# A change to a kernel

A Trainium2 kernel in raw Bass for eight cores. Each change is traced through the code before it is run; then its result is given, and at the end why.

## The inputs

From the reference program:

~~~python
kernel_name = 'mk_recurrent_d1_jaxref_1024_8783a4'
~~~

The reference program's inputs, by name, type and shape, before any split over the cores:

~~~text
L0_attn_x: float32 [8, 4096, 1024]
L0_attn_decay_logit: float32 [1024]
L0_attn_W: float32 [1024, 1024]
L0_attn_b: float32 [1024]
L0_attn_conv_w: float32 [1024, 1, 5]
L0_attn_conv_b: float32 [1024]
L0_ffn_cn_w1: float32 [1024, 1024]
L0_ffn_cn_b1: float32 [1024]
L0_ffn_cn_w2: float32 [1024, 512]
L0_ffn_cn_b2: float32 [512]
L0_ffn_cn_w3: float32 [512, 256]
L0_ffn_cn_b3: float32 [256]
L0_ffn_cn_w4: float32 [256, 1]
L0_ffn_cn_b4: float32 [1]
L0_ffn_gc_w1: float32 [1024, 512]
L0_ffn_gc_b1: float32 [512]
L0_ffn_gc_w2: float32 [512, 256]
L0_ffn_gc_b2: float32 [256]
L0_ffn_gc_w3: float32 [256, 1]
L0_ffn_gc_b3: float32 [1]
L0_ffn_adaptive_range: float32 [1]
~~~

## The kernel

This version passes the check below. Parts that the changes do not touch are left out, as marked.

~~~python
import numpy as np
from contextlib import ExitStack
import concourse.bass as bass
import concourse.mybir as mybir
from concourse.bass_utils import run_bass_kernel_spmd
F32 = mybir.dt.float32
BF16 = mybir.dt.bfloat16
AF = mybir.ActivationFunctionType
ALU = mybir.AluOpType
AX = mybir.AxisListType
P = 128
D = 1024
NCH = D // P
T = 4096
TT = 256
NT = T // TT
NB = T // P
EPS = 1e-5
N_CORES = 8
GROUPS = [(0,), (1,), (2, 3), (4, 5), (6, 7), (8, 9), (10, 11), (12, 13), (14,), (15,)]
def group_of(i):
    return [i in g for g in GROUPS].index(True)
SV_DL = 0
SV_BATT = 8
SV_CONVB = 16
# ... lines 26 to 30 left out
SV_CW = 44
SV_W4 = 84
SV_G3 = 86
SV = 88
def build_nc():
    nc = bass.Bass("TRN2", target_bir_lowering=False)
    xt = nc.dram_tensor("x_t", [NT, P, NCH * TT], F32, kind="ExternalInput").ap()
    xr_h = nc.dram_tensor("x_n", [NT, P, 2 * D], F32, kind="ExternalInput").ap()
    wts_h = nc.dram_tensor("w_ret_t", [4, P, 2 * D], F32, kind="ExternalInput").ap()
    w1_h = nc.dram_tensor("cn_w1", [P, NCH, D], F32, kind="ExternalInput").ap()
    w2_h = nc.dram_tensor("cn_w2", [P, NCH, 512], F32, kind="ExternalInput").ap()
    w3_h = nc.dram_tensor("cn_w3", [P, 4, 256], F32, kind="ExternalInput").ap()
    g1_h = nc.dram_tensor("gc_w1", [P, NCH, 512], F32, kind="ExternalInput").ap()
    g2_h = nc.dram_tensor("gc_w2", [P, 4, 256], F32, kind="ExternalInput").ap()
    sv_h = nc.dram_tensor("svec", [P, SV], F32, kind="ExternalInput").ap()
    sr_h = nc.dram_tensor("srow", [1, 4], F32, kind="ExternalInput").ap()
    yt = nc.dram_tensor("y_t", [NT, P, NCH * TT], F32, kind="ExternalOutput").ap()
    scr = nc.dram_tensor("scr_stats", [NB * 2 * P], F32, kind="Internal").ap()
    uses = [0] * 8
    slot = {}
    held = [None] * 8
    def place(key, bank):
        slot[key] = (bank, uses[bank], held[bank])
        uses[bank] += 1
        held[bank] = key
    held[6] = ("z", 0)
    place(("mr", 0), 4)
    place(("mr", 1), 5)
    for j in range(4):
        place(("u", 0, j), (2 * j) % 6)
        place(("v", 0, j), (2 * j + 1) % 6)
    place(("l2", 0, 0, 0), 2)
    place(("l2", 0, 0, 1), 3)
    place(("l3", 0, 0), 4)
    place(("l4", 0, 0), 5)
    for d in range(4):
        place(("a", 0, d), d)
    place("gz", 4)
    place("g1", 5)
    place("g2", 6)
    place("g3", 7)
    for k in range(NT):
        if k > 0:
            place(("a", k, 1), 1)
            place(("a", k, 2), 5)
            place(("a", k, 3), 6)
        place(("l2", k, 1, 0), 2)
        place(("l2", k, 1, 1), 3)
        place(("l3", k, 1), 4)
        place(("l4", k, 1), 7)
        if k + 1 < NT:
            for j in range(4):
                place(("u", k + 1, j), 2 * j)
                place(("v", k + 1, j), 2 * j + 1)
        if k + 1 < NT:
            place(("l2", k + 1, 0, 0), 0)
            place(("l2", k + 1, 0, 1), 2)
        place(("l2", k, 2, 0), 1)
        place(("l2", k, 2, 1), 3)
        if k + 1 < NT:
            place(("l3", k + 1, 0), 4)
        place(("l3", k, 2), 5)
        if k + 1 < NT:
            place(("l4", k + 1, 0), 6)
            place(("a", k + 1, 0), 0)
        place(("l4", k, 2), 7)
    with ExitStack() as ctx:
        e_ = ctx.enter_context
        def sb(name, shape, dt):
            return e_(nc.sbuf_tensor(name, shape, dt))
        def sem(name):
            return e_(nc.semaphore(name))
        wtsb = sb("wtsb", [P, NCH, D], BF16)
        w1b = sb("w1b", [P, NCH, D], BF16)
        wy = sb("wy", [P, 4, D], BF16)
# ... lines 106 to 122 left out
        ones_f = sb("ones_f", [P, P], F32)
# ... lines 124 to 133 left out
        MR = sb("MR", [P, 512], F32)
        xn = [sb(f"xn{i}", [P, NCH * TT], F32) for i in range(3)]
# ... lines 136 to 138 left out
        Us = sb("Us", [P, NCH, TT], F32)
        Vs = sb("Vs", [P, NCH, TT], F32)
# ... lines 141 to 143 left out
        pre = sb("pre", [P, 4, 2, TT], F32)
        tk = [sb(f"tk{i}", [P, TT], F32) for i in range(3)]
        kt = [sb(f"kt{i}", [P, TT], F32) for i in range(2)]
        al2 = sb("al2", [P, TT], F32)
        be2 = sb("be2", [P, TT], F32)
        al3, be3 = kt
        sv_ = [sb(f"sret{i}", [P, NCH * TT], F32) for i in range(2)]
        Zb = sb("Zb", [P, NCH * TT], F32)
        Ss = sb("Ss", [P, NCH * TT], F32)
        xsum = sb("xsum", [P, 4, TT], BF16)
        xr = [sb(f"xr{i}", [P, NCH * TT], F32) for i in range(2)]
        pb = [e_(nc.psum_tensor(f"pb{i}", [P, 512], F32)) for i in range(8)]
        gw1b = sv_[1][:].bitcast(BF16).rearrange("p (c m) -> p c m", c=NCH)
        ring = [xr[0], xr[1], Zb, Ss, xn[2]]
        z_sb = scanb[:, 0, :]
        spread = scanb[:].rearrange("p c t -> p (c t)")
        ident = Us[:, 0, 0:P]
        def ct(t):
            return t[:].rearrange("p (c t) -> p c t", c=NCH)
        def bl(t):
            return t[:].rearrange("p (b f) -> p b f", b=2)
        def by_tile(t):
            return t[:].rearrange("p (t b) -> p t b", b=2)
        def shared(k):
            return pre[:].rearrange("p a b t -> p (a b) t") if k == 0 else ct(Ss)
        s_small = sem("s_small")
        s_w1 = sem("s_w1")
        s_w2 = sem("s_w2")
        s_w3 = sem("s_w3")
        s_g1 = sem("s_g1")
        s_g2 = sem("s_g2")
        s_wst = [sem(f"s_wst{i}") for i in range(2)]
        s_rl = [sem(f"s_rl{i}") for i in range(5)]
# ... lines 177 to 184 left out
        s_full = [sem(f"s_full{i}") for i in range(8)]
# ... lines 186 to 189 left out
        s_wy = sem("s_wy")
# ... lines 191 to 203 left out
        s_xn = sem("s_xn")
# ... lines 205 to 207 left out
        s_car = sem("s_car")
        s_sv = sem("s_sv")
        s_xs = sem("s_xs")
        s_sh = sem("s_sh")
        s_snap = sem("s_snap")
        s_ku = sem("s_ku")
        s_uv = sem("s_uv")
        s_h1 = [sem(f"s_h1_{i}") for i in range(3)]
        s_h2 = [sem(f"s_h2_{i}") for i in range(3)]
        s_h3 = [sem(f"s_h3_{i}") for i in range(3)]
        s_tk = [sem(f"s_tk{i}") for i in range(3)]
        s_kd = sem("s_kd")
        s_pm = sem("s_pm")
        s_pre = sem("s_pre")
        s_ev = sem("s_ev")
# ... lines 223 to 228 left out
        def emptied(key):
# ... lines 230 to 233 left out
            kind, k = key[0], key[1]
            if kind == "z":
                return s_gd, 1
            if kind == "mr":
                return s_xn, k + 1
            if kind == "u":
                return s_ku, 4 * k + key[2] + 1
            if kind == "v":
                return s_uv, 4 * k + key[2] + 1
            if kind == "l2":
                return s_h2[key[2]], 4 * k + 2 * key[3] + 2
            if kind == "l3":
                return s_h3[key[2]], 2 * k + 2
            if kind == "l4":
                return s_tk[key[2]], k + 1
            return s_ev, 4 * k + key[2] + 1
        @block.sync
        def _(sync):
            sync.dma_start(out=svec[:], in_=sv_h).then_inc(s_small, 16)
            sync.dma_start(out=srb[:], in_=sr_h.broadcast_to([P, 4])).then_inc(s_small, 16)
            def ring_load(i):
                if i >= 5:
                    sync.wait_ge(s_z, i - 4)
                sync.dma_start(out=ring[i % 5][:], in_=xr_h[i]).then_inc(s_rl[i % 5], 16)
            def x_load(k):
                sync.dma_start(out=xn[k % 3][:], in_=xt[k]).then_inc(s_x[k % 3], 16)
            def w_load(i):
                if i >= 2:
                    sync.wait_ge(s_wc, i - 1)
                sync.dma_start(out=sv_[i % 2][:], in_=wts_h[i]).then_inc(s_wst[i % 2], 16)
            def mr_load(k):
                if k >= 3:
                    sync.wait_ge(s_xn, k)
                sync.wait_ge(s_scr, 128)
                sync.dma_start(
                    out=MR[:], in_=scr[k * 512:(k + 1) * 512].partition_broadcast(P)).then_inc(s_mr, 16)
            def mean_spread(k):
                sync.wait_ge(s_mr, 16 * (k - 1))
                sync.dma_start(out=ct(xn[k % 3]), in_=MR[:, 0:TT].unsqueeze(1).broadcast_to([P, NCH, TT])
                               ).then_inc(s_nm[k % 3], 16)
# ... lines 274 to 290 left out
            for h in range(2):
                sync.wait_ge(s_mrT, h + 1)
                dst = scr[h * 4096:(h + 1) * 4096].rearrange("(j i q) -> i j q", i=4, q=32)
                for i in range(4):
                    sync.dma_start(out=dst[i], in_=mrT[h][32 * i:32 * i + 32, :]).then_inc(s_scr, 16)
            mr_load(2)
            for k in range(NT):
                if k + 2 < NT:
                    if k == 0:
                        sync.wait_ge(s_z, 15)
                    else:
                        sync.wait_ge(s_out3, k)
                    mean_spread(k + 2)
                if k + 3 < NT:
                    mr_load(k + 3)
                if k == NT - 1:
                    sync.wait_ge(s_out3, NT - 2)
                    sync.dma_start(out=xn[(NT - 3) % 3][:], in_=xt[NT - 1]).then_inc(s_xl, 16)
                if k >= 1:
                    sync.wait_ge(s_xa[(k - 1) % 2], 16 * ((k - 1) // 2 + 1))
                    sync.dma_start(out=yt[k - 1], in_=xr[(k - 1) % 2][:]).then_inc(s_out[(k - 1) % 2], 16)
            for h in range(2):
                sync.wait_ge(s_fin, NT + h)
                sync.dma_start(
                    out=yt[NT - 1].rearrange("p (g h f) -> p g h f", g=2, h=2)[:, :, h, :],
                    in_=xr[(NT - 1) % 2][:].rearrange("p (g h f) -> p g h f", g=2, h=2)[:, :, h, :]
                ).then_inc(s_out[(NT - 1) % 2], 16)
            sync.wait_ge(s_out[0], 16 * (NT // 2))
            sync.wait_ge(s_out[1], 16 * (NT // 2 + 1))
        @block.gpsimd
        def _(pool):
            pool.dma_start(out=w1b[:], in_=w1_h).then_inc(s_w1, 16)
            pool.memset(ident, 1.0).then_inc(s_id, 1)
            pool.wait_ge(s_id, 1)
# ... lines 325 to 334 left out
            def halo(k):
                if k + 1 < NT:
                    pool.wait_ge(s_xn, k + 2)
                    pool.tensor_copy(out=xnb[k % 2][:, :, TT + 2:TT + 4], in_=ct(xn[(k + 1) % 3])[:, :, 0:2])
                    if k >= 1:
                        pool.wait_ge(s_ev, 4 * k)
                    pool.tensor_copy(out=xnb[(k + 1) % 2][:, :, 0:2],
                                     in_=ct(xn[k % 3])[:, :, TT - 2:TT]).then_inc(s_halo, 1)
                else:
                    pool.wait_ge(s_ev, 4 * (k - 1))
                    pool.memset(xnb[k % 2][:, :, TT + 2:TT + 4], 0.0).then_inc(s_halo, 1)
            def add_x(k):
                pool.wait_ge(s_nm[k % 3], 16 * ((k - 2) // 3 + 1))
                pool.dma_start(out=xn[k % 3][:], in_=xt[k], accum_op=ALU.add).then_inc(s_xc[k % 3], 16)
            def add_residual(k):
                pool.wait_ge(s_fin, k + 1)
                pool.dma_start(out=xr[k % 2][:], in_=xt[k], accum_op=ALU.add).then_inc(s_xa[k % 2], 16)
            pool.memset(xnb[0][:, :, 0:2], 0.0)
            pool.wait_ge(s_r, 2)
# ... lines 354 to 368 left out
        def _(act):
            act.wait_ge(s_small, 32)
            act.activation(out=a_t[:], in_=svec[:, SV_DL:SV_DL + 8], func=AF.Tanh, scale=0.5).then_inc(s_at, 1)
            def filled(key):
                b, before, _ = slot[key]
                act.wait_ge(s_full[b], before + 1)
                return pb[b]
            def root(g):
                a, b = 2 * GROUPS[g][0], 2 * GROUPS[g][-1] + 2
                act.wait_ge(s_ve, g + 1)
                act.activation(out=sd[:, a:b], in_=sd[:, a:b], func=AF.Sqrt).then_inc(s_sq, 1)
            def cast_x(k):
                act.wait_ge(s_xn, k + 1)
                act.activation(out=xnb[k % 2][:, :, 2:TT + 2], in_=ct(xn[k % 3]), func=AF.Copy).then_inc(s_cast, 1)
            def cast_scan(k):
                act.wait_ge(s_scan, k + 1)
                act.activation(out=svb[:], in_=scanb[:], func=AF.Copy).then_inc(s_sv, 1)
            def gelu_u(k, j):
                bank = filled(("u", k, j))
                for m in (0, 1):
                    act.activation(out=h1[1][:, 2 * j + m, :], in_=bank[:, m * TT:(m + 1) * TT], func=AF.Gelu,
                                   bias=svec[:, SV_B1 + 2 * j + m:SV_B1 + 2 * j + m + 1]).then_inc(s_h1[0], 1)
            def snap(k, j):
                act.wait_ge(s_sh, 4 * k + j + 1)
                if k >= 2:
                    act.wait_ge(s_uv, 4 * (k - 1) + j + 1)
                bank = pb[slot[("u", k, j)][0]]
                act.activation(out=shared(k)[:, 2 * j:2 * j + 2, :], in_=bank[:].rearrange("p (c t) -> p c t", c=2),
                               func=AF.Copy).then_inc(s_snap, 1)
            def keep_u(k, j):
                bank = filled(("u", k, j))
                if k >= 1:
                    act.wait_ge(s_pm, 8 * (k - 1) + 4 + j + 1)
                act.activation(out=Us[:, 2 * j:2 * j + 2, :], in_=bank[:].rearrange("p (c t) -> p c t", c=2),
                               func=AF.Copy).then_inc(s_ku, 1)
            def gelu_pre(k, c, j):
                n = 8 * k + 4 * (c - 1) + j
                act.wait_ge(s_pre, n + 1)
                for m in (0, 1):
                    act.activation(out=h1[0][:, 2 * j + m, :], in_=pre[:, n % 4, m, :], func=AF.Gelu,
                                   bias=svec[:, SV_B1 + 2 * j + m:SV_B1 + 2 * j + m + 1]).then_inc(s_h1[c], 1)
            def gelu2(k, c, d):
                bank = filled(("l2", k, c, d))
                for m in (0, 1):
                    e = 2 * d + m
                    act.activation(out=h2[c == 0][:, e, :], in_=bank[:, m * TT:(m + 1) * TT], func=AF.Gelu,
                                   bias=svec[:, SV_B2 + e:SV_B2 + e + 1]).then_inc(s_h2[c], 1)
            def gelu3(k, c):
                bank = filled(("l3", k, c))
                for m in (0, 1):
                    act.activation(out=h3[c == 0][:, m, :], in_=bank[:, m * TT:(m + 1) * TT], func=AF.Gelu,
                                   bias=svec[:, SV_B3 + m:SV_B3 + m + 1]).then_inc(s_h3[c], 1)
            def tanh_k(k, c):
                bank = filled(("l4", k, c))
                act.activation(out=tk[c][:], in_=bank[:, 0:TT], func=AF.Tanh, scale=0.5,
                               bias=half_b[:, 0:1]).then_inc(s_tk[c], 1)
            def evict(k, d):
                bank = filled(("a", k, d))
                if d == 0 and k >= 2:
                    act.wait_ge(s_fin, k - 1)
                for m in (0, 1):
                    e = 2 * d + m
                    a = act.activation(out=ct(sv_[k % 2])[:, e, :], in_=bank[:, m * TT:(m + 1) * TT],
                                       func=AF.Identity, bias=bsum[:, e:e + 1])
                a.then_inc(s_ev, 1)
            def tanh_out(k):
                act.wait_ge(s_out3, k + 1)
                act.activation(out=Zb[:], in_=Zb[:], func=AF.Silu).then_inc(s_tg, 1)
            act.wait_ge(s_set, 1)
            root(0)
# ... lines 439 to 529 left out
        def _(dve):
# ... lines 531 to 544 left out
            def settle(inst):
                inst.then_inc(s_kd, 1)
                n_kd[0] += 1
                dve.wait_ge(s_kd, n_kd[0])
            def stats(g):
                for i in GROUPS[g]:
                    dve.wait_ge(s_rl[i % 5], 16 * (i // 5 + 1))
                    for b in range(2):
                        for h in range(2):
                            n = dve.bn_stats(out=bnst[:, 2 * (i % 2) + b, h, :],
                                             in_=bl(ring[i % 5])[:, b, h * 512:(h + 1) * 512])
                n.then_inc(s_bn, 1)
                dve.wait_ge(s_bn, g + 1)
                for i in GROUPS[g]:
                    for b in range(2):
                        n = dve.bn_aggr(out=stat[:, i, :, b], in_=bnst[:, 2 * (i % 2) + b, :, :])
                n.then_inc(s_ag, 1)
                dve.wait_ge(s_ag, g + 1)
                a, b = GROUPS[g][0], GROUPS[g][-1] + 1
                dve.tensor_scalar(out=by_tile(sd)[:, a:b, :], in0=stat[:, a:b, 1, :], scalar1=float(EPS),
                                  scalar2=None, op0=ALU.add).then_inc(s_ve, 1)
            def inverse(g):
                a, b = GROUPS[g][0], GROUPS[g][-1] + 1
                dve.wait_ge(s_sq, g + 1)
                dve.reciprocal(out=stat[:, a:b, 1, :], in_=by_tile(sd)[:, a:b, :]).then_inc(s_r, 1)
            def turn(h):
                dve.wait_ge(s_r, group_of(8 * h + 7) + 1)
                settle(dve.tensor_scalar(out=stat[:, 8 * h:8 * h + 8, 0, :], in0=stat[:, 8 * h:8 * h + 8, 0, :],
                                         scalar1=-1.0, scalar2=None, op0=ALU.mult))
                dve.transpose(out=mrT[h][:],
                              in_=stat[:, 8 * h:8 * h + 8, :, :].rearrange("p t s b -> p (t s b)")).then_inc(s_mrT, 1)
            def spread_out(k):
                dve.wait_ge(s_id, 2)
                if k == 0:
                    dve.tensor_copy(out=sel[:], in_=ident[:, 0:P:32])
                dve.wait_ge(s_r, group_of(k) + 1)
                for b in range(2):
                    for s in range(2):
                        n = 4 * k + 2 * b + s
                        i = dve.tensor_scalar(out=spread[:, n * P:(n + 1) * P], in0=ident,
                                              scalar1=stat[:, k, s, b:b + 1], scalar2=None, op0=ALU.mult)
                i.then_inc(s_spread, 1)
            def normalise(k):
                if k < 2:
                    x4 = xn[k % 3][:].rearrange("p (c b q) -> p c b q", c=NCH, b=2)
                    dve.wait_ge(s_full[4 + k], slot[("mr", k)][1] + 1)
                    mr4 = pb[4 + k][:].rearrange("p (b s q) -> p b s q", b=2, s=2)
                    dve.wait_ge(s_x[k % 3], 16)
                    dve.tensor_sub(out=x4, in0=x4,
                                   in1=mr4[:, :, 0, :].unsqueeze(1).broadcast_to([P, NCH, 2, P])).then_inc(s_ln1, 1)
                    dve.wait_ge(s_ln1, k + 1)
                    dve.tensor_mul(out=x4, in0=x4,
                                   in1=mr4[:, :, 1, :].unsqueeze(1).broadcast_to([P, NCH, 2, P])).then_inc(s_xn, 1)
                else:
                    dve.wait_ge(s_xc[k % 3], 16 * ((k - 2) // 3 + 1))
                    dve.tensor_mul(out=ct(xn[k % 3]), in0=ct(xn[k % 3]),
                                   in1=MR[:, TT:2 * TT].unsqueeze(1).broadcast_to([P, NCH, TT])).then_inc(s_xn, 1)
            def pair_sum(k):
                dve.wait_ge(s_cast, k + 1)
                if k >= 1:
                    dve.wait_ge(s_sh, 4 * k)
                x = xnb[k % 2]
                dve.tensor_add(out=xsum[:], in0=x[:, 0:4, 2:TT + 2], in1=x[:, 4:8, 2:TT + 2]).then_inc(s_xs, 1)
            def v_part(k, j):
                b, before, _ = slot[("v", k, j)]
                if k >= 1:
                    dve.wait_ge(s_pre, 8 * (k - 1) + 4 + j + 1)
                dve.wait_ge(s_snap, 4 * k + j + 1)
                dve.wait_ge(s_full[b], before + 1)
                dve.tensor_sub(out=Vs[:, 2 * j:2 * j + 2, :], in0=shared(k)[:, 2 * j:2 * j + 2, :],
                               in1=pb[b][:].rearrange("p (c t) -> p c t", c=2)).then_inc(s_uv, 1)
            def scan(k):
                dve.wait_ge(s_xn, max(k + 1, 2))
                if k >= 1:
                    dve.wait_ge(s_sv, k)
                    dve.wait_ge(s_car, k)
                for c in range(NCH):
                    s = dve.tensor_tensor_scan(
                        out=scanb[:, c, :], data0=a_s[:, c:c + 1].broadcast_to([P, TT]),
                        data1=ct(xn[k % 3])[:, c, :], initial=carry[:, c:c + 1], op0=ALU.mult, op1=ALU.add)
                s.then_inc(s_scan, 1)
                dve.wait_ge(s_scan, k + 1)
                dve.tensor_copy(out=carry[:], in_=scanb[:, :, TT - 1]).then_inc(s_car, 1)
            def scale_w(i):
                dve.wait_ge(s_wst[i % 2], 16 * (i // 2 + 1))
                for b in range(2):
                    c = 2 * i + b
                    w = dve.tensor_scalar(out=wtsb[:, c, :], in0=bl(sv_[i % 2])[:, b, :],
                                          scalar1=oma[:, c:c + 1], scalar2=None, op0=ALU.mult)
                w.then_inc(s_wc, 1)
            def pair(t):
                return t[:].unsqueeze(1).broadcast_to([P, 2, TT])
            def whole(t):
                return t[:].unsqueeze(1).broadcast_to([P, NCH, TT])
            def coupling(c):
                return dve.tensor_scalar(out=tk[c][:], in0=tk[c][:], scalar1=c1col[:], scalar2=c0col[:],
                                         op0=ALU.mult, op1=ALU.add)
            def cycle1(k):
                dve.wait_ge(s_tk[0], k + 1)
                settle(coupling(0))
                def mul(j):
                    n = 8 * k + j
                    dve.wait_ge(s_uv, 4 * k + j + 1)
                    if k >= 1:
                        dve.wait_ge(s_h1[2], 8 * (k - 1) + 2 * j + 2)
                    dve.tensor_mul(out=pre[:, n % 4, :, :], in0=pair(tk[0]),
                                   in1=Vs[:, 2 * j:2 * j + 2, :]).then_inc(s_pm, 1)
                def add(j):
                    n = 8 * k + j
                    dve.wait_ge(s_pm, n + 1)
                    dve.wait_ge(s_ku, 4 * k + j + 1)
                    dve.tensor_add(out=pre[:, n % 4, :, :], in0=pre[:, n % 4, :, :],
                                   in1=Us[:, 2 * j:2 * j + 2, :]).then_inc(s_pre, 1)
                mul(0)
                for j in range(4):
                    if j + 1 < 4:
                        mul(j + 1)
                    add(j)
            def cycle2(k):
                dve.wait_ge(s_tk[1], k + 1)
                settle(coupling(1))
                dve.tensor_add(out=be2[:], in0=tk[0][:], in1=tk[1][:])
                settle(dve.tensor_mul(out=kt[0][:], in0=tk[0][:], in1=tk[1][:]))
                settle(dve.tensor_scalar(out=al2[:], in0=kt[0][:], scalar1=-1.0, scalar2=1.0,
                                         op0=ALU.mult, op1=ALU.add))
                def mul(j):
                    n = 8 * k + 4 + j
                    dve.wait_ge(s_h1[1], 8 * k + 2 * j + 2)
                    dve.tensor_mul(out=pre[:, n % 4, :, :], in0=pair(al2), in1=Us[:, 2 * j:2 * j + 2, :])
                    dve.tensor_mul(out=Vs[:, 2 * j:2 * j + 2, :], in0=pair(be2),
                                   in1=Vs[:, 2 * j:2 * j + 2, :]).then_inc(s_pm, 1)
                def add(j):
                    n = 8 * k + 4 + j
                    dve.wait_ge(s_pm, n + 1)
                    dve.tensor_add(out=pre[:, n % 4, :, :], in0=pre[:, n % 4, :, :],
                                   in1=Vs[:, 2 * j:2 * j + 2, :]).then_inc(s_pre, 1)
                mul(0)
                for j in range(4):
                    if j + 1 < 4:
                        mul(j + 1)
                    add(j)
            def coefficients(k):
                dve.wait_ge(s_tk[2], k + 1)
                settle(coupling(2))
                dve.tensor_mul(out=kt[0][:], in0=tk[2][:], in1=be2[:])
                settle(dve.tensor_mul(out=kt[1][:], in0=tk[2][:], in1=al2[:]))
                dve.tensor_sub(out=al3[:], in0=al2[:], in1=kt[0][:])
                settle(dve.tensor_add(out=be3[:], in0=be2[:], in1=kt[1][:]))
            def rotate(k):
                x = xn[k % 3]
                dve.tensor_mul(out=ct(Zb), in0=whole(al3), in1=ct(x))
                dve.wait_ge(s_halo, k + 1)
                dve.wait_ge(s_cast, k + 1)
                dve.tensor_mul(out=ct(x), in0=whole(be3), in1=ct(x)).then_inc(s_zm, 1)
                dve.wait_ge(s_zm, k + 1)
                dve.tensor_add(out=ct(Zb)[:, 0:2, :], in0=ct(Zb)[:, 0:2, :], in1=ct(x)[:, 4:6, :])
                dve.tensor_sub(out=ct(Zb)[:, 2:4, :], in0=ct(Zb)[:, 2:4, :], in1=ct(x)[:, 6:8, :])
                dve.tensor_sub(out=ct(Zb)[:, 4:6, :], in0=ct(Zb)[:, 4:6, :], in1=ct(x)[:, 0:2, :])
                dve.tensor_add(out=ct(Zb)[:, 6:8, :], in0=ct(Zb)[:, 6:8, :],
                               in1=ct(x)[:, 2:4, :]).then_inc(s_out3, 1)
            def rotate_half(k, h):
                x = xn[k % 3]
                u, w = slice(2 * h, 2 * h + 2), slice(4 + 2 * h, 6 + 2 * h)
                both = [ct(b).rearrange("p (g h d) t -> p g h d t", g=2, h=2)[:, :, h, :, :] for b in (Zb, x)]
                def four(b):
                    return b[:].unsqueeze(1).unsqueeze(1).broadcast_to([P, 2, 2, TT])
# ... lines 711 to 719 left out
            def finish_half(k, h):
                dve.wait_ge(s_tg, k + 1 + h)
                dve.wait_ge(s_ev, 4 * k + 4)
                g, s, x, o = [ct(b).rearrange("p (g h d) t -> p g h d t", g=2, h=2)[:, :, h, :, :]
                              for b in (Zb, sv_[k % 2], xn[(k - 2) % 3], xr[k % 2])]
                dve.tensor_mul(out=g, in0=g, in1=s).then_inc(s_f2, 1)
                dve.wait_ge(s_f2, h + 1)
                dve.wait_ge(s_xl, 16)
                dve.wait_ge(s_out[k % 2], 16 * (k // 2))
                dve.tensor_add(out=o, in0=g, in1=x).then_inc(s_fin, 1)
            def finish(k):
                dve.wait_ge(s_tg, k + 1)
                dve.wait_ge(s_ev, 4 * k + 4)
                if k >= 2:
                    dve.wait_ge(s_out[k % 2], 16 * (k // 2))
                dve.tensor_mul(out=xr[k % 2][:], in0=Zb[:], in1=sv_[k % 2][:]).then_inc(s_fin, 1)
            stats(0)
            inverse(0)
            spread_out(0)
            stats(1)
            inverse(1)
            spread_out(1)
            normalise(0)
            dve.wait_ge(s_w1, 16)
            dve.tensor_add(out=wy[:], in0=w1b[:, 0:4, :], in1=w1b[:, 4:8, :]).then_inc(s_wy, 1)
            dve.wait_ge(s_wy, 1)
            dve.tensor_sub(out=w1b[:, 4:6, :], in0=w1b[:, 4:6, :], in1=w1b[:, 0:2, :])
            dve.tensor_sub(out=w1b[:, 2:4, :], in0=w1b[:, 2:4, :], in1=w1b[:, 6:8, :]).then_inc(s_wx, 1)
            pair_sum(0)
            stats(2)
            inverse(2)
            normalise(1)
            v_part(0, 0)
            scan(0)
            for j in range(1, 3):
                v_part(0, j)
            stats(3)
            inverse(3)
            v_part(0, 3)
            scale_w(0)
            scale_w(1)
            stats(4)
            inverse(4)
            turn(0)
            stats(5)
# ... lines 765 to 778 left out
            dve.wait_ge(s_z, NT)
            dve.tensor_copy(out=z_sb, in_=pb[6][:, 0:256]).then_inc(s_gd, 1)
            dve.wait_ge(s_full[4], slot["gz"][1] + 1)
            dve.tensor_scalar(out=gcvb[:], in0=pb[4][:, 0:8], scalar1=pb[4][:, 8:9], scalar2=float(1.0 / T),
                              op0=ALU.add, op1=ALU.mult).then_inc(s_gd, 1)
            dve.wait_ge(s_ga, 3)
            settle(dve.tensor_mul(out=tgf[:, 1:2], in0=tgf[:, 0:1], in1=srb[:, 2:3]))
            dve.tensor_scalar(out=c0col[:], in0=tgf[:, 1:2], scalar1=0.7, scalar2=0.1, op0=ALU.mult, op1=ALU.add)
            settle(dve.tensor_scalar(out=c1col[:], in0=srb[:, 2:3], scalar1=0.3, scalar2=None, op0=ALU.mult))
            for k in range(NT):
# ... lines 789 to 791 left out
                    rotate(k - 1)
                if k + 1 < NT:
                    pair_sum(k + 1)
                cycle2(k)
                if k + 1 < NT:
                    scan(k + 1)
                    for j in range(4):
                        v_part(k + 1, j)
                if k + 2 < NT:
                    normalise(k + 2)
                if k >= 1:
                    finish(k - 1)
            coefficients(NT - 1)
            rotate_half(NT - 1, 0)
# ... lines 806 to 809 left out
        def _(pe):
            def empty(key):
                b, _, before = slot[key]
                if before is not None:
                    pe.wait_ge(*emptied(before))
                return pb[b], s_full[b]
            def z_sum(i):
                pe.wait_ge(s_r, group_of(i) + 1)
                for b in range(2):
                    for q in range(4):
                        n = 2 * i + b
                        m = pe.matmul(out=pb[6][32 * q:32 * q + 32, 0:256],
                                      lhsT=stat[:, i, 1, b:b + 1].broadcast_to([P, 32]),
                                      rhs=bl(ring[i % 5])[:, b, q * 256:(q + 1) * 256],
                                      start=(n == 0), stop=(n == NB - 1))
                m.then_inc(s_z, 1)
            def spread_rows(k):
                bank, full = empty(("mr", k))
                pe.wait_ge(s_spread, k + 1)
                for n in range(4):
                    i = pe.matmul(out=bank[:, n * P:(n + 1) * P], lhsT=ones_f[:],
                                  rhs=spread[:, (4 * k + n) * P:(4 * k + n + 1) * P], start=True, stop=True)
                i.then_inc(full, 1)
            def product(bank, j, parts, first=True, whole_bank=False):
                for m in (0, 1):
                    e = slice((2 * j + m) * P, (2 * j + m + 1) * P)
                    for n, (w, x) in enumerate(parts):
                        i = pe.matmul(out=bank[:, m * TT:(m + 1) * TT], lhsT=w[:, e], rhs=x,
                                      start=(first and n == 0 and not (whole_bank and m == 1)),
                                      stop=(n == len(parts) - 1), skip_group_check=whole_bank)
                return i
            def y_net(k, j):
                bank, full = empty(("v", k, j))
                x = xnb[k % 2]
                product(bank, j, [(wy[:, n, :], x[:, c, 2:TT + 2]) for n, c in enumerate((0, 1, 6, 7))]
                        ).then_inc(full, 1)
            def s_net(k, j):
                bank, _ = empty(("u", k, j))
                if j == 0:
                    pe.wait_ge(s_xs, k + 1)
                product(bank, j, [(w1b[:, c, :], xsum[:, n, :]) for n, c in enumerate((0, 1, 6, 7))],
                        whole_bank=True).then_inc(s_sh, 1)
            def u_net(k, j):
                bank, full = pb[slot[("u", k, j)][0]], s_full[slot[("u", k, j)][0]]
                pe.wait_ge(s_snap, 4 * k + j + 1)
                product(bank, j, [(w1b[:, c, :], xnb[k % 2][:, c, 2:TT + 2]) for c in range(2, 6)],
                        first=False, whole_bank=True).then_inc(full, 1)
            def layer2_half(k, c, d):
                bank, full = empty(("l2", k, c, d))
                for m in (0, 1):
                    e = 2 * d + m
                    for cc in range(NCH):
                        if e == 0 and cc % 2 == 0:
                            pe.wait_ge(s_h1[c], 8 * k + cc + 2)
                        i = pe.matmul(out=bank[:, m * TT:(m + 1) * TT], lhsT=w2b[:, cc, e * P:(e + 1) * P],
                                      rhs=h1[c == 0][:, cc, :], start=(cc == 0), stop=(cc == NCH - 1))
                i.then_inc(full, 1)
            def layer2(k, c):
                layer2_half(k, c, 0)
                layer2_half(k, c, 1)
            def layer3(k, c):
                bank, full = empty(("l3", k, c))
                for m in (0, 1):
                    for cc in range(4):
                        if m == 0 and cc % 2 == 0:
                            pe.wait_ge(s_h2[c], 4 * k + cc + 2)
                        i = pe.matmul(out=bank[:, m * TT:(m + 1) * TT], lhsT=w3b[:, cc, m * P:(m + 1) * P],
                                      rhs=h2[c == 0][:, cc, :], start=(cc == 0), stop=(cc == 3))
                i.then_inc(full, 1)
            def layer4(k, c):
                bank, full = empty(("l4", k, c))
                for cc in range(2):
                    pe.wait_ge(s_h3[c], 2 * k + cc + 1)
                    i = pe.matmul(out=bank[:, 0:TT], lhsT=w4b[:, cc, :], rhs=h3[c == 0][:, cc, :],
                                  start=(cc == 0), stop=(cc == 1))
                i.then_inc(full, 1)
            def attention(k, e):
                key = ("a", k, e // 2)
# ... lines 888 to 895 left out
                    pe.wait_ge(s_halo, k + 1)
                for t in range(5):
                    i = pe.matmul(out=o, lhsT=diag[:, e * 5 + t, :], rhs=xnb[k % 2][:, e, t:t + TT],
                                  start=False, stop=(t == 4))
                if e % 2 == 1:
                    i.then_inc(full, 1)
            pe.wait_ge(s_set, 1)
            spread_rows(0)
            z_sum(0)
            spread_rows(1)
            z_sum(1)
            z_sum(2)
            pe.wait_ge(s_w1, 16)
            pe.wait_ge(s_wy, 1)
            pe.wait_ge(s_cast, 1)
            for j in range(3):
                y_net(0, j)
                s_net(0, j)
            pe.wait_ge(s_wx, 1)
            u_net(0, 0)
            u_net(0, 1)
            z_sum(3)
            y_net(0, 3)
            s_net(0, 3)
            u_net(0, 2)
            u_net(0, 3)
            for i in range(4, 7):
                z_sum(i)
            pe.wait_ge(s_w2, 16)
            layer2(0, 0)
            pe.wait_ge(s_w3, 16)
            layer3(0, 0)
# ... lines 928 to 942 left out
            for h in range(2):
                pe.matmul(out=bank[:, h:NCH:2], lhsT=z_sb[:, h * P:(h + 1) * P], rhs=sel[:], start=True, stop=True)
            pe.matmul(out=bank[:, 8:9], lhsT=ones_f[:], rhs=rmsum[:], start=True, stop=True).then_inc(full, 1)
            bank, full = empty("g1")
            pe.wait_ge(s_gd, 2)
            pe.wait_ge(s_g1, 16)
            for m in range(4):
                for c in range(NCH):
                    i = pe.matmul(out=bank[:, m:m + 1], lhsT=gw1b[:, c, m * P:(m + 1) * P],
                                  rhs=gcvb[:, c:c + 1], start=(c == 0), stop=(c == NCH - 1))
            i.then_inc(full, 1)
            bank, full = empty("g2")
            pe.wait_ge(s_ga, 1)
            pe.wait_ge(s_g2, 16)
            for m in range(2):
                for c in range(4):
                    i = pe.matmul(out=bank[:, m:m + 1], lhsT=gw2b[:, c, m * P:(m + 1) * P],
                                  rhs=gch1b[:, c:c + 1], start=(c == 0), stop=(c == 3))
            i.then_inc(full, 1)
            bank, full = empty("g3")
            pe.wait_ge(s_ga, 2)
            for c in range(2):
                i = pe.matmul(out=bank[:, 0:1], lhsT=gw3b[:, c, :], rhs=gch2b[:, c:c + 1],
                              start=(c == 0), stop=(c == 1))
            i.then_inc(full, 1)
            attention(0, 6)
            attention(0, 7)
# ... lines 970 to 1007 left out
def kernel(**inputs):
    x = np.asarray(inputs["L0_attn_x"], dtype=np.float32)
    W = np.asarray(inputs["L0_attn_W"], dtype=np.float32)
    svec = np.zeros((P, SV), dtype=np.float32)
    def col_layout(v, nch):
        return np.ascontiguousarray(np.asarray(v, dtype=np.float32).reshape(nch, P).T)
# ... lines 1014 to 1029 left out
    def w_layout(w, nch):
        w = np.asarray(w, np.float32)
        return np.ascontiguousarray(w.reshape(nch, P, w.shape[1]).transpose(1, 0, 2))
# ... lines 1033 to 1060 left out
~~~

## The check

Each version is built for the chip and then run in the instruction-level simulator with its race detector on. The run must end, and the outputs must be finite and agree with the reference within bounds. A version can fail by a data race, a semaphore race, a deadlock, NaN or inf, wrong values, a read of memory that it has not written, or a refusal by the build. The simulator fills memory that was never written with NaN and refuses most reads of bytes that still belong to an earlier tile.

## Change 1, to the kernel above

~~~diff
--- before.py
+++ after.py
@@ -54,46 +54,51 @@
         uses[bank] += 1
         held[bank] = key
     held[6] = ("z", 0)
-    place(("mr", 0), 4)
-    place(("mr", 1), 5)
+    place(("mr", 0), 0)
+    place(("mr", 1), 7)
     for j in range(4):
-        place(("u", 0, j), (2 * j) % 6)
-        place(("v", 0, j), (2 * j + 1) % 6)
+        place(("u", 0, j), (0, 2, 4, 0)[j])
+        place(("v", 0, j), 2 * j + 1)
     place(("l2", 0, 0, 0), 2)
-    place(("l2", 0, 0, 1), 3)
-    place(("l3", 0, 0), 4)
-    place(("l4", 0, 0), 5)
-    for d in range(4):
-        place(("a", 0, d), d)
+    place(("l2", 0, 0, 1), 4)
+    place(("l3", 0, 0), 0)
+    place(("l4", 0, 0), 2)
+    place(("a", 0, 0), 4)
+    place(("a", 0, 1), 0)
+    place(("a", 0, 2), 2)
     place("gz", 4)
-    place("g1", 5)
+    place("g1", 0)
     place("g2", 6)
-    place("g3", 7)
+    place("g3", 4)
+    place(("a", 0, 3), 2)
+    r = (0, 2, 4, 6)
     for k in range(NT):
         if k > 0:
-            place(("a", k, 1), 1)
-            place(("a", k, 2), 5)
-            place(("a", k, 3), 6)
-        place(("l2", k, 1, 0), 2)
-        place(("l2", k, 1, 1), 3)
-        place(("l3", k, 1), 4)
-        place(("l4", k, 1), 7)
+            place(("a", k, 1), r[1])
+        place(("l2", k, 1, 0), r[2])
+        place(("l2", k, 1, 1), r[3])
+        if k > 0:
+            place(("a", k, 2), r[0])
+        place(("l3", k, 1), r[2])
+        place(("l4", k, 1), r[3])
+        if k > 0:
+            place(("a", k, 3), r[1])
+        r = r[2:] + r[:2]
         if k + 1 < NT:
             for j in range(4):
-                place(("u", k + 1, j), 2 * j)
+                place(("u", k + 1, j), r[j])
                 place(("v", k + 1, j), 2 * j + 1)
+            place(("l2", k + 1, 0, 0), r[0])
+            place(("l2", k + 1, 0, 1), r[1])
+        place(("l2", k, 2, 0), r[2])
         if k + 1 < NT:
-            place(("l2", k + 1, 0, 0), 0)
-            place(("l2", k + 1, 0, 1), 2)
-        place(("l2", k, 2, 0), 1)
-        place(("l2", k, 2, 1), 3)
+            place(("l3", k + 1, 0), r[0])
+        place(("l2", k, 2, 1), r[3])
         if k + 1 < NT:
-            place(("l3", k + 1, 0), 4)
-        place(("l3", k, 2), 5)
-        if k + 1 < NT:
-            place(("l4", k + 1, 0), 6)
-            place(("a", k + 1, 0), 0)
-        place(("l4", k, 2), 7)
+            place(("l4", k + 1, 0), r[1])
+            place(("a", k + 1, 0), r[0])
+        place(("l3", k, 2), r[2])
+        place(("l4", k, 2), r[3])
     with ExitStack() as ctx:
         e_ = ctx.enter_context
         def sb(name, shape, dt):
@@ -149,23 +154,21 @@
         al3, be3 = kt
         sv_ = [sb(f"sret{i}", [P, NCH * TT], F32) for i in range(2)]
         Zb = sb("Zb", [P, NCH * TT], F32)
-        Ss = sb("Ss", [P, NCH * TT], F32)
         xsum = sb("xsum", [P, 4, TT], BF16)
         xr = [sb(f"xr{i}", [P, NCH * TT], F32) for i in range(2)]
         pb = [e_(nc.psum_tensor(f"pb{i}", [P, 512], F32)) for i in range(8)]
         gw1b = sv_[1][:].bitcast(BF16).rearrange("p (c m) -> p c m", c=NCH)
-        ring = [xr[0], xr[1], Zb, Ss, xn[2]]
+        vs_flat = Vs[:].rearrange("p c t -> p (c t)")
+        ring = [xr[0], xr[1], Zb, vs_flat, xn[2]]
         z_sb = scanb[:, 0, :]
         spread = scanb[:].rearrange("p c t -> p (c t)")
         ident = Us[:, 0, 0:P]
         def ct(t):
             return t[:].rearrange("p (c t) -> p c t", c=NCH)
         def bl(t):
-            return t[:].rearrange("p (b f) -> p b f", b=2)
+            return t[:, :].rearrange("p (b f) -> p b f", b=2)
         def by_tile(t):
             return t[:].rearrange("p (t b) -> p t b", b=2)
-        def shared(k):
-            return pre[:].rearrange("p a b t -> p (a b) t") if k == 0 else ct(Ss)
         s_small = sem("s_small")
         s_w1 = sem("s_w1")
         s_w2 = sem("s_w2")
@@ -211,7 +214,7 @@
         s_sh = sem("s_sh")
         s_snap = sem("s_snap")
         s_ku = sem("s_ku")
-        s_uv = sem("s_uv")
+        s_vr = sem("s_vr")
         s_h1 = [sem(f"s_h1_{i}") for i in range(3)]
         s_h2 = [sem(f"s_h2_{i}") for i in range(3)]
         s_h3 = [sem(f"s_h3_{i}") for i in range(3)]
@@ -238,8 +241,6 @@
                 return s_xn, k + 1
             if kind == "u":
                 return s_ku, 4 * k + key[2] + 1
-            if kind == "v":
-                return s_uv, 4 * k + key[2] + 1
             if kind == "l2":
                 return s_h2[key[2]], 4 * k + 2 * key[3] + 2
             if kind == "l3":
@@ -254,7 +255,7 @@
             def ring_load(i):
                 if i >= 5:
                     sync.wait_ge(s_z, i - 4)
-                sync.dma_start(out=ring[i % 5][:], in_=xr_h[i]).then_inc(s_rl[i % 5], 16)
+                sync.dma_start(out=ring[i % 5][:, :], in_=xr_h[i]).then_inc(s_rl[i % 5], 16)
             def x_load(k):
                 sync.dma_start(out=xn[k % 3][:], in_=xt[k]).then_inc(s_x[k % 3], 16)
             def w_load(i):
@@ -390,10 +391,9 @@
                                    bias=svec[:, SV_B1 + 2 * j + m:SV_B1 + 2 * j + m + 1]).then_inc(s_h1[0], 1)
             def snap(k, j):
                 act.wait_ge(s_sh, 4 * k + j + 1)
-                if k >= 2:
-                    act.wait_ge(s_uv, 4 * (k - 1) + j + 1)
-                bank = pb[slot[("u", k, j)][0]]
-                act.activation(out=shared(k)[:, 2 * j:2 * j + 2, :], in_=bank[:].rearrange("p (c t) -> p c t", c=2),
+                if k >= 1:
+                    act.wait_ge(s_vr, 4 * (k - 1) + j + 1)
+                act.activation(out=pb[slot[("v", k, j)][0]][:], in_=pb[slot[("u", k, j)][0]][:],
                                func=AF.Copy).then_inc(s_snap, 1)
             def keep_u(k, j):
                 bank = filled(("u", k, j))
@@ -587,8 +587,9 @@
             def normalise(k):
                 if k < 2:
                     x4 = xn[k % 3][:].rearrange("p (c b q) -> p c b q", c=NCH, b=2)
-                    dve.wait_ge(s_full[4 + k], slot[("mr", k)][1] + 1)
-                    mr4 = pb[4 + k][:].rearrange("p (b s q) -> p b s q", b=2, s=2)
+                    bank, before, _ = slot[("mr", k)]
+                    dve.wait_ge(s_full[bank], before + 1)
+                    mr4 = pb[bank][:].rearrange("p (b s q) -> p b s q", b=2, s=2)
                     dve.wait_ge(s_x[k % 3], 16)
                     dve.tensor_sub(out=x4, in0=x4,
                                    in1=mr4[:, :, 0, :].unsqueeze(1).broadcast_to([P, NCH, 2, P])).then_inc(s_ln1, 1)
@@ -605,14 +606,6 @@
                     dve.wait_ge(s_sh, 4 * k)
                 x = xnb[k % 2]
                 dve.tensor_add(out=xsum[:], in0=x[:, 0:4, 2:TT + 2], in1=x[:, 4:8, 2:TT + 2]).then_inc(s_xs, 1)
-            def v_part(k, j):
-                b, before, _ = slot[("v", k, j)]
-                if k >= 1:
-                    dve.wait_ge(s_pre, 8 * (k - 1) + 4 + j + 1)
-                dve.wait_ge(s_snap, 4 * k + j + 1)
-                dve.wait_ge(s_full[b], before + 1)
-                dve.tensor_sub(out=Vs[:, 2 * j:2 * j + 2, :], in0=shared(k)[:, 2 * j:2 * j + 2, :],
-                               in1=pb[b][:].rearrange("p (c t) -> p c t", c=2)).then_inc(s_uv, 1)
             def scan(k):
                 dve.wait_ge(s_xn, max(k + 1, 2))
                 if k >= 1:
@@ -632,6 +625,8 @@
                     w = dve.tensor_scalar(out=wtsb[:, c, :], in0=bl(sv_[i % 2])[:, b, :],
                                           scalar1=oma[:, c:c + 1], scalar2=None, op0=ALU.mult)
                 w.then_inc(s_wc, 1)
+            def halves(bank):
+                return bank[:].rearrange("p (c t) -> p c t", c=2)
             def pair(t):
                 return t[:].unsqueeze(1).broadcast_to([P, 2, TT])
             def whole(t):
@@ -643,23 +638,23 @@
                 dve.wait_ge(s_tk[0], k + 1)
                 settle(coupling(0))
                 def mul(j):
-                    n = 8 * k + j
-                    dve.wait_ge(s_uv, 4 * k + j + 1)
+                    b, before, _ = slot[("v", k, j)]
+                    dve.wait_ge(s_full[b], before + 1)
                     if k >= 1:
                         dve.wait_ge(s_h1[2], 8 * (k - 1) + 2 * j + 2)
-                    dve.tensor_mul(out=pre[:, n % 4, :, :], in0=pair(tk[0]),
-                                   in1=Vs[:, 2 * j:2 * j + 2, :]).then_inc(s_pm, 1)
-                def add(j):
-                    n = 8 * k + j
-                    dve.wait_ge(s_pm, n + 1)
-                    dve.wait_ge(s_ku, 4 * k + j + 1)
-                    dve.tensor_add(out=pre[:, n % 4, :, :], in0=pre[:, n % 4, :, :],
-                                   in1=Us[:, 2 * j:2 * j + 2, :]).then_inc(s_pre, 1)
+                    dve.tensor_mul(out=pre[:, j, :, :], in0=pair(tk[0]), in1=halves(pb[b])).then_inc(s_pm, 1)
+                def add(j, n):
+                    dve.wait_ge(s_pm, 8 * k + j + n)
+                    dve.wait_ge(s_ku, 4 * k + j + n)
+                    p = pre[:, j:j + n, :, :].rearrange("p a b t -> p (a b) t")
+                    dve.tensor_add(out=p, in0=p, in1=Us[:, 2 * j:2 * (j + n), :]).then_inc(s_pre, n)
                 mul(0)
-                for j in range(4):
-                    if j + 1 < 4:
-                        mul(j + 1)
-                    add(j)
+                mul(1)
+                mul(2)
+                add(0, 2)
+                mul(3)
+                add(2, 1)
+                add(3, 1)
             def cycle2(k):
                 dve.wait_ge(s_tk[1], k + 1)
                 settle(coupling(1))
@@ -667,22 +662,31 @@
                 settle(dve.tensor_mul(out=kt[0][:], in0=tk[0][:], in1=tk[1][:]))
                 settle(dve.tensor_scalar(out=al2[:], in0=kt[0][:], scalar1=-1.0, scalar2=1.0,
                                          op0=ALU.mult, op1=ALU.add))
-                def mul(j):
-                    n = 8 * k + 4 + j
-                    dve.wait_ge(s_h1[1], 8 * k + 2 * j + 2)
-                    dve.tensor_mul(out=pre[:, n % 4, :, :], in0=pair(al2), in1=Us[:, 2 * j:2 * j + 2, :])
+                def v_mul(j):
+                    if k >= 1:
+                        dve.wait_ge(s_pre, 8 * k)
                     dve.tensor_mul(out=Vs[:, 2 * j:2 * j + 2, :], in0=pair(be2),
-                                   in1=Vs[:, 2 * j:2 * j + 2, :]).then_inc(s_pm, 1)
-                def add(j):
-                    n = 8 * k + 4 + j
-                    dve.wait_ge(s_pm, n + 1)
-                    dve.tensor_add(out=pre[:, n % 4, :, :], in0=pre[:, n % 4, :, :],
-                                   in1=Vs[:, 2 * j:2 * j + 2, :]).then_inc(s_pre, 1)
-                mul(0)
-                for j in range(4):
-                    if j + 1 < 4:
-                        mul(j + 1)
-                    add(j)
+                                   in1=halves(pb[slot[("v", k, j)][0]])).then_inc(s_vr, 1)
+                def u_mul(j, n):
+                    dve.wait_ge(s_h1[1], 8 * k + 2 * (j + n))
+                    dve.tensor_mul(out=pre[:, j:j + n, :, :].rearrange("p a b t -> p (a b) t"),
+                                   in0=al2[:].unsqueeze(1).broadcast_to([P, 2 * n, TT]),
+                                   in1=Us[:, 2 * j:2 * (j + n), :]).then_inc(s_pm, n)
+                def add(j, n):
+                    dve.wait_ge(s_vr, 4 * k + j + n)
+                    dve.wait_ge(s_pm, 8 * k + 4 + j + n)
+                    p = pre[:, j:j + n, :, :].rearrange("p a b t -> p (a b) t")
+                    dve.tensor_add(out=p, in0=p, in1=Vs[:, 2 * j:2 * (j + n), :]).then_inc(s_pre, n)
+                v_mul(0)
+                v_mul(1)
+                u_mul(0, 2)
+                v_mul(2)
+                v_mul(3)
+                add(0, 2)
+                u_mul(2, 1)
+                u_mul(3, 1)
+                add(2, 1)
+                add(3, 1)
             def coefficients(k):
                 dve.wait_ge(s_tk[2], k + 1)
                 settle(coupling(2))
@@ -741,7 +745,8 @@
             spread_out(1)
             normalise(0)
             dve.wait_ge(s_w1, 16)
-            dve.tensor_add(out=wy[:], in0=w1b[:, 0:4, :], in1=w1b[:, 4:8, :]).then_inc(s_wy, 1)
+            dve.scalar_tensor_tensor(out=wy[:], in0=w1b[:, 0:4, :], scalar=-1.0, in1=w1b[:, 4:8, :],
+                                     op0=ALU.mult, op1=ALU.subtract).then_inc(s_wy, 1)
             dve.wait_ge(s_wy, 1)
             dve.tensor_sub(out=w1b[:, 4:6, :], in0=w1b[:, 4:6, :], in1=w1b[:, 0:2, :])
             dve.tensor_sub(out=w1b[:, 2:4, :], in0=w1b[:, 2:4, :], in1=w1b[:, 6:8, :]).then_inc(s_wx, 1)
@@ -749,13 +754,9 @@
             stats(2)
             inverse(2)
             normalise(1)
-            v_part(0, 0)
             scan(0)
-            for j in range(1, 3):
-                v_part(0, j)
             stats(3)
             inverse(3)
-            v_part(0, 3)
             scale_w(0)
             scale_w(1)
             stats(4)
@@ -795,8 +796,6 @@
                 cycle2(k)
                 if k + 1 < NT:
                     scan(k + 1)
-                    for j in range(4):
-                        v_part(k + 1, j)
                 if k + 2 < NT:
                     normalise(k + 2)
                 if k >= 1:
@@ -839,10 +838,11 @@
                                       stop=(n == len(parts) - 1), skip_group_check=whole_bank)
                 return i
             def y_net(k, j):
-                bank, full = empty(("v", k, j))
+                b = slot[("v", k, j)][0]
+                pe.wait_ge(s_snap, 4 * k + j + 1)
                 x = xnb[k % 2]
-                product(bank, j, [(wy[:, n, :], x[:, c, 2:TT + 2]) for n, c in enumerate((0, 1, 6, 7))]
-                        ).then_inc(full, 1)
+                product(pb[b], j, [(wy[:, n, :], x[:, c, 2:TT + 2]) for n, c in enumerate((0, 1, 6, 7))],
+                        first=False, whole_bank=True).then_inc(s_full[b], 1)
             def s_net(k, j):
                 bank, _ = empty(("u", k, j))
                 if j == 0:
@@ -899,7 +899,12 @@
                                   start=False, stop=(t == 4))
                 if e % 2 == 1:
                     i.then_inc(full, 1)
+            def written(b):
+                pe.matmul(out=pb[b][:], lhsT=ones_f[:], rhs=ones_f[:].unsqueeze(1).broadcast_to([P, 4, P]),
+                          start=True, stop=True)
             pe.wait_ge(s_set, 1)
+            for b in (1, 3, 5):
+                written(b)
             spread_rows(0)
             z_sum(0)
             spread_rows(1)
@@ -909,15 +914,18 @@
             pe.wait_ge(s_wy, 1)
             pe.wait_ge(s_cast, 1)
             for j in range(3):
+                s_net(0, j)
+            for j in range(3):
                 y_net(0, j)
-                s_net(0, j)
             pe.wait_ge(s_wx, 1)
             u_net(0, 0)
             u_net(0, 1)
             z_sum(3)
-            y_net(0, 3)
+            pe.wait_ge(s_xn, 2)
+            written(7)
             s_net(0, 3)
             u_net(0, 2)
+            y_net(0, 3)
             u_net(0, 3)
             for i in range(4, 7):
                 z_sum(i)
~~~

### Trace

1. Hunks in order.
- Placement table: layers, attention and gate move to banks 0, 2, 4, 6; `v` is in 1, 3, 5, 7, for which v(0,3) moves from 1 to 7; `mr` goes to 0 and 7.
- `Ss` and `shared` go; `vs_flat` is ring slot 3; `bl` and `ring_load` index `[:, :]`.
- `s_uv` becomes `s_vr`; `emptied` loses kind "v".
- `snap` copies the u bank into the v bank (PSUM to PSUM) under `s_vr`.
- `normalise` takes its bank from `slot`.
- `v_part` and its calls go.
- `cycle1` and `cycle2` read v from PSUM; `pre`, `s_pm` and `s_pre` work in steps of n; Vs is written in `cycle2`.
- `wy` changes sign.
- `y_net` accumulates with no start, after `s_snap`.
- `written(b)` is new, and the opening tensor order changes.

2. Algebra. Formerly Vs = s - y with `wy` = a + b. Now `scalar=-1.0, op0=ALU.mult, op1=ALU.subtract` gives -a - b, and `y_net` adds it to s in the bank. The value is again s - y. `s_wy` still precedes the in-place changes to w1b chunks 2 to 5. Operands are SBUF, 3-D and of one shape, so they are legal.

3. Does `y_net` add to ScalarE's data or overwrite it? The Trainium skill's PSUM page says engine writes leave the written-bits alone, and a matmul without `first_mm` adds only where the bit is set. `written(b)` writes 128 partitions by 512 fp32 columns, a full bank, so every bit is set. Banks 1, 3, 5 get it first. Bank 7 gets it after `spread_rows(1)`, whose four starts each clear the bank. In the new table no later starting matmul lands in an odd bank: l2, l3, l4 and a use r, a rotation of 0, 2, 4, 6; gate banks are 4, 0, 6, 4. The bits last for all 16 tiles. ones_f is valid after `s_set`, as for `spread_rows`.

4. Bank 7 at the start: could `written(7)` hit DVE's reading of mr 1? `pe.wait_ge(s_xn, 2)` covers it: `normalise(1)` counts on its mul, after its sub was awaited through `s_ln1`. Could that wait hang? `z_sum(3)` just before already needs `s_r` 3, and `normalise(1)` follows `inverse(2)` on DVE, needing x and the spread rows already issued. No cycle.

5. Counts in odd banks. s_full[1] rises only in `y_net`: v(0,0) before=0, v(15,0) before=15. s_full[7] has mr 1 first, so v(0,3) waits for 2; `written` adds none. Bank 0 at k=0: mr 0, u(0,0), u(0,3); s_net(0,0) waits s_xn 1, s_net(0,3) waits s_ku 1. u_net(0,0) was issued earlier, so ScalarE can reach that count.

6. Even banks. k=0: l2(0,1,*) take 4 and 6 after g3 and g2; l3 takes 4, l4 takes 6. r turns to (4,6,0,2): u(1,*) follow l3(0,1), l4(0,1), g1, a(0,3). l2(1,0,*) take 4, 6; l2(0,2,*) take 0, 2; l3(1,0) 4, l4(1,0) 6, a(1,0) 4; l3(0,2) 0, l4(0,2) 2. k=1: a(1,1) 6, l2(1,1,*) 0 and 2, a(1,2) 4 after a(1,0), l3 0, l4 2, a(1,3) 6 after a(1,1). r returns to (0,2,4,6). At k=15 only the c=1, a and c=2 entries remain, on separate pairs. The two interleaved chains use disjoint pairs, so their relative order cannot upset a count.

7. v bank lifetime. snap(k,j) waits s_sh and, for k>=1, s_vr 4(k-1)+j+1, counted by `v_mul(j)`, the last reader; cycle1's `mul` precedes it and its `s_pm` was awaited. For k=0 s_sh also follows `written` in tensor order, and the TensorE page states in-order matmul completion. `y_net` waits s_snap, `mul` waits s_full. At k=7, j=2: snap waits s_vr 27, and v_mul(2) of tile 6 makes 27. No bank conflict is left between these three engines.

8. Grouped counts. In `cycle1(k)`, s_pm goes 8k+1 to 8k+4; add(0,2) waits 8k+2. In `cycle2(k)`, u_mul(0,2) goes to 8k+6, then 8k+7, 8k+8; add(0,2) waits 8k+6 and s_vr 4k+2. s_pre goes 8k+2, +3, +4, then +6, +7, +8. gelu_pre's thresholds, 8k+1 to 8k+8, are each met only after the needed add. keep_u for j=0 waits 8(k-1)+5, satisfied by 6, after Us 0 to 3 were read. u_mul(0,2) waits s_h1[1] 8k+4, exactly two gelu_pre calls. Is an increment of 2 on a compute instruction legal? The overview says compute semaphores step by 1, while the language text says they can; the printed code does not settle the builder's stance, so some risk stays.

9. Vs now doubles as ring slot 3. Loads 3, 8, 13 are read by stats and z_sum; the first other write is v_mul of cycle2(0), after DVE's `wait_ge(s_z, NT)`. Later, v_mul waits s_pre 8k, so all adds of tile k-1 have read Vs. v_mul reads be2, and the later settled instructions cover it. `pre` no longer holds shared data at k=0, so nothing is overwritten.

10. Waits lost with `v_part`: normalise(k+2) no longer follows y_net(k+1). xnb[k%2] right halo: halo(k-1) already waited s_ev 4(k-1), so attention(k-2) had finished reading. cast_x(k) versus y_net(k-2): cycle1(k-2) waited its s_full. Against attention(k-2), cast_x relies on ScalarE's own evict order, partly left out. tk[0] is safe: keep_u waits on cycle2's s_pm, and l2(k+1,0,0) waits s_ku before tanh_k(k+1,0).

11. New circular waits? `y_net(k,j)` now needs snap(k,j), hence s_net(k,j) first. The opening order was turned round accordingly: s_net 0 to 2, then y_net 0 to 2, and s_net(0,3) before y_net(0,3). The loop at lines 970 to 1007 and ScalarE's order at 439 to 529 are left out and not edited; for each k and j they must issue s_net before y_net and snap before gelu_u, and tanh_k(k,1) before snap(k+1,0), which waits v_mul. The attention(0,6) call after g3 agrees with a(0,3) being placed last. No printed line shows a cycle.

12. Operands: `mul` and `v_mul` take one PSUM input each, snap writes fp32 to PSUM from ScalarE, and the broadcast rhs is 512 columns. All are allowed by the PSUM page. Space falls by 8 KiB per partition.

13. Weighing: the printed counts close. The riskiest new access is `y_net`'s accumulation onto snap's data in banks 1, 3, 5, 7, closed by `written` and `pe.wait_ge(s_snap, 4 * k + j + 1)`. Deadlock through unseen issue order is the main remaining danger, ahead of a refusal of the increment by 2. The forecast is a pass.

Verdict before the run: it passes the check (chance of passing: 69 in 100).

### Result

The version passed the check. It also gave the right result on a Trainium2 chip.

## Why change 1 passed

A near version deadlocked:

~~~text
DeadlockException: Deadlock detected!
simulate(): machine quiescent with 5 timeline(s) still parked — deadlock:
  Core 0: PE waits for DVE, DVE waits for PE.
  Core 0: PE is stuck at I-4001 (EventSemaphore, just before kernel.py:819): s_r (Sem147) is 2 and must be >= 3. DVE I-2290 (Reciprocal, kernel.py:569) would add 1, but comes 30 instructions after I-2260, where DVE is stuck; 7 more instructions would add to it.
  Core 0: DVE is stuck at I-2260 (EventSemaphore, just before kernel.py:593): s_full4 (Sem133) is 0 and must be >= 1. PE I-4113 (Matmult, kernel.py:835) would add 1, but comes 112 instructions after I-4001, where PE is stuck; 83 more instructions would add to it.
[cut]
~~~

From that version to this one:

~~~diff
--- before.py
+++ after.py
@@ -588,6 +588,7 @@
                 if k < 2:
                     x4 = xn[k % 3][:].rearrange("p (c b q) -> p c b q", c=NCH, b=2)
-                    dve.wait_ge(s_full[4 + k], slot[("mr", k)][1] + 1)
-                    mr4 = pb[4 + k][:].rearrange("p (b s q) -> p b s q", b=2, s=2)
+                    bank, before, _ = slot[("mr", k)]
+                    dve.wait_ge(s_full[bank], before + 1)
+                    mr4 = pb[bank][:].rearrange("p (b s q) -> p b s q", b=2, s=2)
                     dve.wait_ge(s_x[k % 3], 16)
                     dve.tensor_sub(out=x4, in0=x4,
~~~

The easiest break was the old form of `normalise`, which fixed its bank as `pb[4 + k]` and its wait as `s_full[4 + k]`. The new table moves `("mr", 0)` to bank 0 and `("mr", 1)` to bank 7, and `spread_rows` signals the semaphore of the bank that `slot` names. The version that passed reads `bank, before, _ = slot[("mr", k)]` in `normalise` too, so waiter and producer agree.

The near version kept the fixed bank. `normalise(0)` waited for s_full4 >= 1, while `spread_rows(0)` raised `s_full[0]`. In the new table the first entry in bank 4 is `("u", 0, 2)`, so the Matmult I-4113 named in the message is likely `u_net(0, 2)`. That lies behind `z_sum(2)`, which waits for s_r >= 3. `inverse(2)`, the third increment of s_r, comes after `normalise(0)` on DVE. DVE at I-2260 and PE at I-4001 therefore wait on each other, with s_r at 2 and s_full4 at 0.

The fixed 4 + k was right in the earlier kernel because its table had `place(("mr", 0), 4)` and `place(("mr", 1), 5)`. The rule comes from the code: each wait must name a semaphore that its producer raises, or one that work after the producer raises without needing the waiter first. The message confirms it. What the near version would do at k = 1, on bank 5, was not run.

The trace in hindsight. The forecast was right. Steps 3, 5 and 7 carried it: written-bits, bank counts and v-bank lifetime. The `normalise` edit was listed in step 1 but its wait was never matched to the semaphore that `spread_rows` raises (step 4 notes only that `normalise(1)` needs the spread rows issued), so that risk was left unclosed.

Step 6 is false: at k=15 "the c=1, a and c=2 entries remain, on separate pairs". c=1 is in 0 and 2; a(15,1) to a(15,3) use 6, 4, 6, and l2, l3 and l4 of c=2 use 4, 6, 4, 6, so a and c=2 share a pair.

The result settles step 8's doubt: an increment of n=2 was accepted and ran right. Step 11 rested on left-out issue order, as did evict order in step 10; the simulator run ended without deadlock or race.

To carry over. When a placement table moves a buffer to another bank, check every consumer that computes its bank or semaphore by a formula such as `4 + k` instead of reading the table, and follow what the stale wait would actually be waiting for.
